# Two attention layers with deformable convolution, group norm and batch whitening

A Trainium2 kernel in raw Bass, and a series of changes to it. Each change is traced through the code, then its result is given.

The kernel takes 32 images through five stages, `A`, `B`, `C1`, `C2` and `C3`, software-pipelined so that one iteration works on several images; `order` fixes the sequence of steps and every engine queue walks it. Apart from the attention sums in `o`, matmul results pass through two PSUM rings: `dring`, filled by the tensor engine and drained by the vector engine under `d_full` and `d_read`, and `ering`, drained by the scalar engine under `e_full` and `e_read`. The sync queue moves constants, images and intermediates, and the gpsimd queue gathers the samples of the deformable convolution into `G`. After the image loop the tensor and vector engines alternate through `f_dve` and `f_pe` to turn the accumulated `sig` into the whitening weights `w2` and bias `b2`. A final loop applies these to the stored `x2_d`, two images at a time, and reuses `G` as its output buffer.

## The inputs

The reference program's inputs, by name, type and shape:

~~~text
x: float32 [32, 64, 32, 32]
L0_conv_wq: float32 [16, 64]
L0_conv_bq: float32 [16]
L0_conv_wk: float32 [16, 64]
L0_conv_bk: float32 [16]
L0_conv_wv: float32 [64, 64]
L0_conv_bv: float32 [64]
L0_conv_gamma: float32 [1]
L1_conv_mask_attention: float32 [2, 64, 24, 24]
L1_conv_w_tm: float32 [4, 64, 3, 3]
L1_conv_b_tm: float32 [4]
L1_conv_w_tr: float32 [2, 64, 3, 3]
L1_conv_b_tr: float32 [2]
L1_conv_w_deform: float32 [64, 64, 3, 3]
L1_conv_bn_gamma: float32 [64]
L1_conv_bn_beta: float32 [64]
L1_conv_bn_mean: float32 [64]
L1_conv_bn_var: float32 [64]
L2_conv_gn_w: float32 [64]
L2_conv_gn_b: float32 [64]
L2_conv_w_qkv: float32 [192, 64]
L2_conv_b_qkv: float32 [192]
L2_conv_w_proj: float32 [64, 64]
L2_conv_b_proj: float32 [64]
L3_conv_weight: float32 [1, 64, 1, 1]
L3_conv_bias: float32 [1, 64, 1, 1]
~~~

## The kernel

This version passes the check below. Parts that the changes do not touch are left out, as marked.

~~~python
from contextlib import ExitStack
import concourse.bass as bass
import numpy as np
from concourse import mybir
F32 = mybir.dt.float32
BF16 = mybir.dt.bfloat16
I32 = mybir.dt.int32
ALU = mybir.AluOpType
ACT = mybir.ActivationFunctionType
AX = mybir.AxisListType
IMAGES, C, H, W = 32, 64, 32, 32
PX = H * W
P = 128
TILES = PX // P
HALF = PX // 2
D = 16
HEADS = C // D
TAPS = 9
CORNERS = 4
PARTS = 6
ROWS = PARTS * D
MROW = ROWS
STACK = ROWS + 2
ONE = C
STAT_PARTS = (0, 0, 1, 1, 0, 2)
MOV_PARTS = (0, 1, 0, 1, 2, 0)
MAP_H, MAP_W = H + 1, W + 2
TABLE = MAP_H * MAP_W
EPS = 1e-5
GROUP = 16
STEPS = 5
REG = ((-1, -1, -1, 0, 0, 0, 1, 1, 1), (-1, 0, 1, -1, 0, 1, -1, 0, 1))
CONV_GROUPS = ((0, 1, 2), (3, 4), (5, 6), (7, 8))
OFFS = 2 * TAPS
SHIFT = {"A": 0, "B": 1, "C1": 2, "C2": 3, "C3": 4}
LAST_SHIFT = 4
D_STEPS = {"qk0": 1, "max0": 1, "offsets": 1, "deform": 1, "stat": 1, "qk2": 1, "max2": 1, "sums": 1, "proj": 1,
           "sigma": 1}
E_STEPS = {"v0": 1, "mrow0": 1, "exp0": 1, "xt": 1, "conv": 1, "turn": 2, "v2": 1, "mrow2": 1, "exp2": 1, "x2t": 1}
D_USES = {"A": 10, "B": 8, "C1": 34, "C2": 0, "C3": 4}
E_USES = {"A": 24, "B": 16, "C1": 10, "C2": 64, "C3": 2}
SPLITS, NEGS, NORMS, OFFSET_OPS, STAT_OPS = 3, 2, 3, 14, 23
class Image:
    def __init__(self, j, c):
        self.j, self.c = j, c
        self.parity = c % 2
        self.n = c if isinstance(j, int) else j * 2 + c
    def at(self, per_image, k):
        const = self.c * per_image + k
        return const if isinstance(self.j, int) else self.j * (2 * per_image) + const
    def at_own_parity(self, per_image, k):
        const = self.c // 2 * per_image + k
        return const if isinstance(self.j, int) else self.j * per_image + const
class Iteration:
# ... lines 55 to 66 left out
    def _count(self, ring, uses, name, args, use):
        const, slope = self.numbers[(ring, name, *args, use)] + 1, 0
        for s, sh in SHIFT.items():
            if isinstance(self.j, int):
                const += uses[s] * min(max(self.c - sh, 0), IMAGES)
            else:
                const += uses[s] * (self.c - sh)
                slope += 2 * uses[s]
        return const if isinstance(self.j, int) else self.j * slope + const
    def d(self, name, *args, use=0):
        return self._count("d", D_USES, name, args, use)
    def e(self, name, *args, use=0):
        return self._count("e", E_USES, name, args, use)
    def slot(self, ring, name, *args, use=0):
        return self.numbers[(ring, name, *args, use)] % 2
    def before(self):
        return Iteration(self.j, self.c - 1)
    def has_before(self, stage):
        return not isinstance(self.j, int) or 0 <= self.c - 1 - SHIFT[stage] < IMAGES
def wait(eng, sem, value):
    if not (isinstance(value, int) and value <= 0):
        eng.wait_ge(sem, value)
class Chain:
    def __init__(self, eng, sem, image, per_image, first=0):
        self.eng, self.sem, self.image, self.per_image, self.k = eng, sem, image, per_image, first
    def __call__(self, instruction):
        self.k += 1
        instruction.then_inc(self.sem, 1)
        self.eng.wait_ge(self.sem, self.image.at(self.per_image, self.k))
def order(image):
    s = []
    if "A" in image:
        s += [(0.0, "load"), (0.6, "qk0"), (0.61, "split0"), (0.62, "spread0"), (0.65, "v0", 0), (0.66, "v0", 1)]
        s += [(1.3 + 0.08 * t, "max0", t) for t in range(TILES)]
        s += [(1.95, "neg0"), (2.02, "mrow0", 0), (2.04, "mrow0", 1)]
        s += [(2.1 + 0.08 * u, "exp0", u // 2, u % 2) for u in range(16)]
        s += [(3.45, "pv0_end"), (3.46, "norm0"), (3.75, "shift0"), (3.7, "xt", 0), (3.72, "xt", 1), (3.74, "map"),
              (3.9, "conv", 0), (4.0, "conv", 1), (4.15, "offsets")]
    if "B" in image:
        s += [(t - 0.3, "gather", t) for t in range(TILES)]
        s += [(t + 0.1, "scale", t) for t in range(TILES)]
        s += [(t + 0.5, "turn", t) for t in range(TILES)]
        s += [(t + 0.85, "deform", t) for t in range(TILES)]
        s += [(t + 0.95, "relu", t) for t in range(TILES)]
    if "C1" in image:
        s += [(0.2, "stat"), (0.44, "qk2"), (0.45, "split2"), (0.46, "spread2"), (0.47, "v2", 0), (0.48, "v2", 1),
              (0.9, "keep")]
        s += [(2.0 + 0.17 * u, "max2", u // TILES, u % TILES) for u in range(32)]
        s += [(2.0 + 0.17 * (8 * h + 7) + 0.01, "neg2", h) for h in range(HEADS)]
        s += [(2.0 + 0.17 * (8 * h + 7) + 0.3 + 0.1 * b, "mrow2", h, b) for h in range(HEADS) for b in range(2)]
    if "C2" in image:
        s += [(4.3 + 0.054 * u, "exp2", u // 4, u % 4) for u in range(64)]
        s += [(7.95, "pv2_end")]
    if "C3" in image:
        s += [(0.02, "attended"), (0.12, "sums"), (0.4, "proj", 0), (0.41, "proj", 1), (0.42, "store"),
              (0.85, "x2t", 0), (0.86, "x2t", 1), (1.15, "sigma")]
    return sorted(s, key=lambda step: step[0])
def build(nc, a, out):
    with ExitStack() as ctx:
        def sb(name, shape, dt=F32):
            return ctx.enter_context(nc.sbuf_tensor(name, shape, dt))
        def sem(name):
            return ctx.enter_context(nc.semaphore(name))
        parts0_d = nc.dram_tensor("parts0_d", (2, 3, 2 * D, PX), BF16, kind="Internal").ap()
        parts2_d = nc.dram_tensor("parts2_d", (2, 3, 2 * C, PX), BF16, kind="Internal").ap()
        table_d = [nc.dram_tensor(f"table{p}_d", (TABLE, 2 * C), F32, kind="Internal").ap() for p in range(2)]
        x2_d = nc.dram_tensor("x2_d", (IMAGES, C, PX), F32, kind="Internal").ap()
# ... lines 134 to 177 left out
        G = sb("G", [P, 2, TAPS * CORNERS * C])
# ... lines 179 to 209 left out
        dring = [ctx.enter_context(nc.psum_tensor(f"dring{i}", [P, PX], F32)) for i in range(2)]
        ering = [ctx.enter_context(nc.psum_tensor(f"ering{i}", [P, HALF], F32)) for i in range(2)]
        o = ctx.enter_context(nc.psum_tensor("o", [P, PX], F32))
# ... lines 213 to 220 left out
        neg0_done, pv0_done, norm0_done, shifted = sem("neg0_done"), sem("pv0_done"), sem("norm0_done"), sem("shifted")
        map_out, offsets_done = sem("map_out"), sem("offsets_done")
        gathered = [sem("gathered0"), sem("gathered1")]
        scaled, x1_ready = sem("scaled"), sem("x1_ready")
        stat_done, kept_ready = sem("stat_done"), sem("kept_ready")
        split2, parts2_out, stacks2_in = sem("split2"), sem("parts2_out"), sem("stacks2_in")
        neg2_done, pv2_done, o2_read = sem("neg2_done"), sem("pv2_done"), sem("o2_read")
        normed2, x2_out = sem("normed2"), sem("x2_out")
        carried = sem("carried")
        f_dve, f_pe, f_hold = sem("f_dve"), sem("f_pe"), sem("f_hold")
        fin_in = [sem("fin_in0"), sem("fin_in1")]
        fin_out = [sem("fin_out0"), sem("fin_out1")]
        loads = (
            (identf, "identf"), (identb, "identb"), (wqk0, "wqk0"), (wv0, "wv0"), (w6, "w6"), (grid, "grid"),
            (gather_sel, "gather_sel"), (wqk2, "wqk2"), (wv2, "wv2"), (qscale, "qscale"), (group_mean, "group_mean"),
            (sum_sel, "sum_sel"), (wproj, "wproj"), (vecs, "vecs"), (w3row, "w3row"), (mask, "mask"), (wd, "wd"))
        D_ALL = IMAGES * sum(D_USES.values())
        def run(eng, steps):
            def iteration(it):
                for _, name, *args in it.steps:
                    if name in steps:
                        steps[name](it, *args)
            for c in range(LAST_SHIFT):
                iteration(Iteration(0, c))
            with eng.Fori(LAST_SHIFT // 2, IMAGES // 2) as j:
                for c in range(2):
                    iteration(Iteration(j, c))
            for c in range(IMAGES, IMAGES + LAST_SHIFT):
                iteration(Iteration(0, c))
        ones = (xin[ONE:ONE + 1, :, :], ha[ONE:ONE + 1, :], x2[ONE:ONE + 1, :], xc[ONE:ONE + 1, :, :],
                xl[ONE:ONE + 1, :], xr[ONE:ONE + 1, :], stat0[MROW:STACK, :], stat2[MROW:STACK, :, :, :])
        blanks = (xc[0:C, :, :], xl[0:C, :], xr[0:C, :], zeros[:], sig[:], stat_in[:], woff[:], w2[:], nothing[:])
        N_ONES = len(ones) + len(blanks)
        N_PREP = 18 + 24 + 15
        fin_src = [p2[:, b, 0:2, :].rearrange("p a n -> p (a n)") for b in range(2)]
        fin_dst = [G[:, b, 0:PX] for b in range(2)]
        x2_pairs = x2_d.rearrange("(m two) c n -> m (two c) n", two=2)
        out_pairs = out.rearrange("(m two) c h w -> m (two c) (h w)", two=2)
        block = ctx.enter_context(nc.Block())
        @block.sync
        def _(sp):
            for tile, name in loads:
                sp.dma_start(tile[:], a[name]).then_inc(s_w, 16)
            sp.wait_ge(s_ones, N_ONES)
            borders = [t.rearrange("(y x) c -> y x c", x=MAP_W) for t in table_d]
            for m in range(2):
                for y in (0, MAP_H - 1):
                    sp.dma_start(borders[m][y, :, :], zeros[0:MAP_W, :]).then_inc(s_border, 16)
            sp.wait_ge(s_border, 16 * 4)
            for m in range(2):
                for x in (0, MAP_W - 1):
                    sp.dma_start(borders[m][:, x, :], zeros[0:MAP_H, :]).then_inc(s_border, 16)
            sp.wait_ge(s_border, 16 * 8)
            def load(it):
                n = it.image["A"]
                wait(sp, norm0_done, n.at(NORMS, -NORMS))
                sp.dma_start(xin[0:C, n.parity, :], a["x"][bass.ds(n.n, 1), :, :].rearrange("o c n -> (o c) n"))\
                    .then_inc(x_in[n.parity], 16)
            def spread0(it):
# ... lines 280 to 288 left out
            def table(it):
                n = it.image["A"]
                sp.wait_ge(e_read, it.e("xt", 1))
                for b in range(2):
                    wait(sp, gathered[b], n.at(TILES // 2 * TAPS * 16, -TILES // 2 * TAPS * 16))
                rows = table_d[n.parity].rearrange("(y x) (s c) -> y x s c", x=MAP_W, s=2)
                for r in range(P // W):
                    for s in range(2):
                        y = r + 1 - s
                        to = rows[y:y + 4 * (TILES - 1) + 1:4, 1:W + 1, s, :]
                        sp.dma_start(to.rearrange("t x c -> x t c"), xt[W * r:W * r + W, :, :]).then_inc(map_out, 16)
            def spread2(it):
                n = it.image["C1"]
                sp.wait_ge(split2, n.at(SPLITS, SPLITS))
                sp.dma_start(parts2_d[n.parity].rearrange("t r n -> r t n"), parts2[:]).then_inc(parts2_out, 16)
                sp.wait_ge(parts2_out, n.at(16, 16))
                for b in range(PARTS):
                    for stack, part, at in ((mov2, MOV_PARTS[b], 0), (stat2, STAT_PARTS[b], C)):
                        src = parts2_d[n.parity, part, at:at + C, :].rearrange("(h d) n -> d h n", h=HEADS)
                        sp.dma_start(stack[D * b:D * b + D, n.parity, :, :], src).then_inc(stacks2_in, 16)
            def store(it):
                n = it.image["C3"]
                sp.wait_ge(d_read, it.d("proj", 1))
                sp.dma_start(x2_d[bass.ds(n.n, 1), :, :].rearrange("o c n -> (o c) n"), x2[0:C, :]).then_inc(x2_out, 16)
            run(sp, {"load": load, "spread0": spread0, "map": table, "spread2": spread2, "store": store})
            sp.wait_ge(x2_out, 16 * IMAGES)
            with sp.Fori(0, IMAGES // 4) as j:
                for b in range(2):
                    sp.wait_ge(d_full, j * 2 + (D_ALL + b - 1))
                    sp.dma_start(fin_src[b], x2_pairs[bass.ds(j * 2 + b, 1), :, :].rearrange("o c n -> (o c) n"))\
                        .then_inc(fin_in[b], 16)
                for b in range(2):
                    sp.wait_ge(d_read, j * 2 + (D_ALL + b + 1))
                    sp.dma_start(out_pairs[bass.ds(j * 2 + b, 1), :, :].rearrange("o c n -> (o c) n"), fin_dst[b])\
                        .then_inc(fin_out[b], 16)
            for b in range(2):
                sp.wait_ge(fin_out[b], 16 * IMAGES // 4)
        @block.gpsimd
        def _(pool):
            pool.wait_ge(s_ones, N_ONES)
            def gather(it, t):
                n = it.image["B"]
                if t == 0:
                    pool.wait_ge(offsets_done, n.at(OFFSET_OPS, OFFSET_OPS))
                    pool.wait_ge(map_out, n.at(8 * 16, 8 * 16))
                wait(pool, carried, n.at(TILES, t))
                wait(pool, scaled, n.at(2 * TILES, 2 * (t - 2) + 1))
                pool.tensor_tensor(nothing[:], nothing[:], nothing[:], ALU.add).then_inc(carried, 1)
                for k in range(TAPS):
                    pool.indirect_dma_start(
                        G[:, t % 2, CORNERS * C * k:CORNERS * C * (k + 1)], None, table_d[n.parity],
                        bass.IndirectOffsetOnAxis(idx[:, n.parity, t, k:k + 1], 0)).then_inc(gathered[t % 2], 16)
            run(pool, {"gather": gather})
        @block.vector
        def _(dve):
            def newton_rsqrt(step, v, y, t):
                step(dve.tensor_scalar(y.bitcast(I32), v.bitcast(I32), 1, None, ALU.logical_shift_right))
                step(dve.tensor_scalar(y.bitcast(I32), y.bitcast(I32), -1.0, float(0x5F3759DF), ALU.mult, ALU.add))
                for _ in range(3):
                    step(dve.scalar_tensor_tensor(t, y, v, y, ALU.mult, ALU.mult))
                    step(dve.tensor_scalar(t, t, -0.5, 1.5, ALU.mult, ALU.add))
                    step(dve.tensor_tensor(y, y, t, ALU.mult))
            def take(it, name, *args):
                dve.wait_ge(d_full, it.d(name, *args))
                return dring[it.slot("d", name, *args)]
            def split(it, name, n, parts, sem, rows, scale):
# ... lines 355 to 357 left out
                if scale is None:
                    step(dve.tensor_copy(parts[:, 0, :], slot))
                    dve.tensor_tensor(rs, slot, parts[:, 0, :], ALU.subtract).then_inc(d_read, 1)
                else:
                    step(dve.tensor_scalar(parts[:, 0, :], slot, scale, None, ALU.mult))
                    dve.scalar_tensor_tensor(rs, slot, scale, parts[:, 0, :], ALU.mult, ALU.subtract)\
                        .then_inc(d_read, 1)
                dve.wait_ge(d_read, it.d(name))
                step(dve.tensor_copy(parts[:, 1, :], rs))
                step(dve.tensor_tensor(parts[:, 2, :], rs, parts[:, 1, :], ALU.subtract))
            def split_l0(it):
                n = it.image["A"]
                wait(dve, parts0_out, n.at(16, 0))
                split(it, "qk0", n, parts0, split0, 2 * D, None)
            def max0(it, t):
                slot = take(it, "max0", t)
                dve.tensor_reduce(mx0[:, t:t + 1], slot[:], AX.X, ALU.max).then_inc(d_read, 1)
            def neg(it, last, sem, n, per_image, first, mx, to):
                dve.wait_ge(d_read, last)
                step = Chain(dve, sem, n, per_image, first)
                step(dve.tensor_scalar(to[:, :, 0], mx, -1.0, None, ALU.mult))
                step(dve.scalar_tensor_tensor(to[:, :, 1], mx, -1.0, to[:, :, 0], ALU.mult, ALU.subtract))
            def neg_l0(it):
                n = it.image["A"]
                if it.has_before("A"):
                    dve.wait_ge(e_full, it.before().e("mrow0", 1))
                neg(it, it.d("max0", TILES - 1), neg0_done, n, NEGS, 0, mx0[:], neg0[:])
            def norm0(it):
                n = it.image["A"]
                dve.wait_ge(pv0_done, n.at(16, 16))
                step = Chain(dve, norm0_done, n, NORMS)
                step(dve.reciprocal(r0[:], o[C:2 * C, :]))
                step(dve.scalar_tensor_tensor(r0[:], o[0:C, :], gamma, r0[:], ALU.mult, ALU.mult))
                step(dve.tensor_tensor(xc[0:C, n.parity, W:W + PX], r0[:], xin[0:C, n.parity, :], ALU.add))
            def offsets(it):
                n = it.image["A"]
                slot = take(it, "offsets").rearrange("p (t c) -> p t c", c=P)
                step = Chain(dve, offsets_done, n, OFFSET_OPS)
                dve.tensor_tensor(pos[:], slot[:, :, 0:OFFS], grid[:], ALU.add).then_inc(d_read, 1)
                dve.wait_ge(d_read, it.d("offsets"))
                step(dve.tensor_scalar(pos[:], pos[:], float(H + 1), 0.0, ALU.min, ALU.max))
                step(dve.tensor_copy(rnd[:], pos[:]))
# ... lines 400 to 414 left out
            def scale(it, t):
# ... lines 416 to 422 left out
                elif it.has_before("B"):
                    dve.wait_ge(e_full, it.before().e("turn", TILES + t - 2, use=1))
                step = Chain(dve, scaled, n, 2 * TILES, 2 * t)
                g = G[:, t % 2, :].rearrange("p (k c d) -> p k c d", k=TAPS, c=CORNERS)
# ... lines 427 to 430 left out
            def deform(it, t):
                n = it.image["B"]
                slot = take(it, "deform", t)
                wait(dve, x1_ready, n.at(TILES, t - 1))
                dve.scalar_tensor_tensor(y1[:, t % 2, :], slot[0:C, 0:P], bn[:, 1:2],
                                         xc[0:C, n.parity, W + t * P:W + (t + 1) * P], ALU.mult, ALU.add)\
                    .then_inc(d_read, 1)
            def stat(it):
                n = it.image["C1"]
                dve.wait_ge(x1_ready, n.at(TILES, TILES))
# ... lines 441 to 448 left out
                slot = take(it, "stat")
                dve.tensor_copy(gm[:, 0:2], slot[0:C, 0:2]).then_inc(d_read, 1)
                dve.wait_ge(d_read, it.d("stat"))
                step(dve.tensor_tensor(gm[:, 2:3], gm[:, 0:1], gm[:, 0:1], ALU.mult))
                step(dve.scalar_tensor_tensor(gm[:, 3:4], gm[:, 1:2], EPS, gm[:, 2:3], ALU.add, ALU.subtract))
# ... lines 454 to 457 left out
                if it.has_before("C1"):
                    dve.wait_ge(e_full, it.before().e("v2", 1))
                step(dve.tensor_scalar(ha[0:C, :], x1[:, n.parity, :], gm[:, 5:6], gm[:, 7:8], ALU.mult, ALU.add))
                assert step.k == STAT_OPS
            def split_l2(it):
                n = it.image["C1"]
                wait(dve, parts2_out, n.at(16, 0))
                split(it, "qk2", n, parts2, split2, P, qscale[:])
            def max2(it, h, t):
                slot = take(it, "max2", h, t)
                dve.tensor_reduce(mx2[:, h, t:t + 1], slot[:], AX.X, ALU.max).then_inc(d_read, 1)
            def neg_l2(it, h):
                n = it.image["C1"]
                if it.has_before("C1"):
                    dve.wait_ge(e_full, it.before().e("mrow2", h, 1))
                neg(it, it.d("max2", h, TILES - 1), neg2_done, n, NEGS * HEADS, NEGS * h, mx2[:, h, :], neg2[:, h])
            def sums(it):
                n = it.image["C3"]
                slot = take(it, "sums")
                if it.has_before("C3"):
                    dve.wait_ge(d_full, it.before().d("sigma"))
                dve.wait_ge(o2_read, n.at(1, 1))
                dve.reciprocal(r2[:], slot[:]).then_inc(d_read, 1)
                dve.wait_ge(d_read, it.d("sums"))
                dve.tensor_tensor(r2[:], r2[:], att[:], ALU.mult).then_inc(normed2, 1)
            def proj(it, b):
                n = it.image["C3"]
                slot = take(it, "proj", b)
                if b == 0:
                    dve.wait_ge(kept_ready, n.at(1, 1))
                    wait(dve, x2_out, n.at(16, 0))
                    if it.has_before("C3"):
                        dve.wait_ge(e_full, it.before().e("x2t", 1))
                cols = slice(b * HALF, (b + 1) * HALF)
                dve.scalar_tensor_tensor(x2[0:C, cols], slot[0:C, 0:HALF], b_proj, kept[:, n.parity, cols],
                                         ALU.add, ALU.add).then_inc(d_read, 1)
            def sigma(it):
                slot = take(it, "sigma")
                dve.tensor_tensor(sig[:], sig[:], slot[0:C, 0:P], ALU.add).then_inc(d_read, 1)
            for tile in ones:
                dve.memset(tile, 1.0).then_inc(s_ones, 1)
            for tile in blanks:
                dve.memset(tile, 0.0).then_inc(s_ones, 1)
            dve.wait_ge(s_w, 16 * len(loads))
            dve.wait_ge(s_ones, N_ONES)
            step = Chain(dve, s_prep, Image(0, 0), 0)
# ... lines 504 to 517 left out
            run(dve, {"split0": split_l0, "max0": max0, "neg0": neg_l0, "norm0": norm0, "offsets": offsets,
                      "scale": scale, "deform": deform, "stat": stat, "split2": split_l2, "max2": max2,
                      "neg2": neg_l2, "sums": sums, "proj": proj, "sigma": sigma})
            dve.wait_ge(d_read, D_ALL)
            step = Chain(dve, f_dve, Image(0, 0), 0)
            count = [0]
            small = dring[0]
            def product():
                count[0] += 1
                dve.wait_ge(f_pe, count[0])
            def hold(instruction):
                held[0] += 1
                instruction.then_inc(f_hold, 1)
                dve.wait_ge(f_hold, held[0])
            held = [0]
            hold(dve.tensor_scalar(mean[:], sig[:, C:C + 1], 1.0 / (IMAGES * PX), None, ALU.mult))
            step(dve.tensor_scalar(cov[:], sig[:, 0:C], 1.0 / (IMAGES * PX), None, ALU.mult))
            product()
            step(dve.tensor_copy(mrow[:], small[0:1, 0:C]))
            product()
            hold(dve.tensor_tensor(cov[:], cov[:], small[0:C, 0:C], ALU.subtract))
            hold(dve.scalar_tensor_tensor(cov[:], identf[0:C, 0:C], EPS, cov[:], ALU.mult, ALU.add))
            hold(dve.tensor_tensor(cov[:], cov[:], mask[:], ALU.mult))
            hold(dve.tensor_tensor(tmp[:], cov[:], identf[0:C, 0:C], ALU.mult))
            step(dve.tensor_reduce(tr[:, 0:1], tmp[:], AX.X, ALU.add))
            product()
            hold(dve.tensor_copy(tr[:, 1:2], small[0:C, 0:1]))
            hold(dve.reciprocal(tr[:, 2:3], tr[:, 1:2]))
            hold(dve.tensor_scalar(cov[:], cov[:], tr[:, 2:3], None, ALU.mult))
            newton_rsqrt(hold, tr[:, 1:2], tr[:, 2:3], tr[:, 3:4])
            step(dve.tensor_copy(pm[:], identf[0:C, 0:C]))
            for k in range(STEPS):
                product()
                step(dve.tensor_copy(pa[:], small[0:C, 0:C]))
                product()
                step(dve.tensor_copy(tmp[:], small[0:C, 0:C]))
                product()
                hold(dve.tensor_scalar(pm[:], pm[:], 1.5, None, ALU.mult))
                (step if k < STEPS - 1 else hold)(dve.scalar_tensor_tensor(pm[:], small[0:C, 0:C], -0.5, pm[:], ALU.mult, ALU.add))
            hold(dve.scalar_tensor_tensor(w2[0:C, 0:C], pm[:], tr[:, 2:3], w3row[:], ALU.mult, ALU.mult))
            step(dve.tensor_copy(w2[C:P, C:P], w2[0:C, 0:C]))
            product()
            hold(dve.tensor_tensor(b2[0:C, :], bias3, small[0:C, 0:1], ALU.subtract))
            step(dve.tensor_copy(b2[C:P, :], b2[0:C, :]))
            with dve.Fori(0, IMAGES // 4) as j:
                for b in range(2):
                    dve.wait_ge(d_full, j * 2 + (D_ALL + b + 1))
                    dve.wait_ge(fin_out[b], j * 16)
                    dve.tensor_scalar(fin_dst[b], dring[b][:], b2[:], None, ALU.add).then_inc(d_read, 1)
        @block.tensor
        def _(pe):
            def d_slot(it, name, *args):
                wait(pe, d_read, it.d(name, *args) + (-2))
                return dring[it.slot("d", name, *args)]
            def e_slot(it, name, *args, use=0):
                wait(pe, e_read, it.e(name, *args, use=use) + (-2))
                return ering[it.slot("e", name, *args, use=use)]
            def mm(to, lhsT, rhs, start=True, stop=True):
                return pe.matmul(to, lhsT, rhs, start=start, stop=stop)
            def halves(to, lhsT, rhs):
                for b in range(2):
                    last = mm(to[:, b * HALF:(b + 1) * HALF], lhsT, rhs[:, b * HALF:(b + 1) * HALF])
                return last
            def qk0(it):
                n = it.image["A"]
                pe.wait_ge(x_in[n.parity], n.at_own_parity(16, 16))
                halves(d_slot(it, "qk0")[0:2 * D, :], wqk0[:], xin[:, n.parity, :]).then_inc(d_full, 1)
            def v_l0(it, b):
                n = it.image["A"]
                slot = e_slot(it, "v0", b)
                for t in range(4):
                    px = (4 * b + t) * P
                    last = mm(slot[:, t * P:(t + 1) * P], xin[:, n.parity, px:px + P], wv0[:])
                last.then_inc(e_full, 1)
            def max0(it, t):
                n = it.image["A"]
                if t == 0:
                    pe.wait_ge(stacks0_in, n.at(2 * PARTS * 16, 2 * PARTS * 16))
                halves(d_slot(it, "max0", t), mov0[0:ROWS, t * P:(t + 1) * P], stat0[0:ROWS, :]).then_inc(d_full, 1)
            def mrow0(it, b):
                n = it.image["A"]
                slot = e_slot(it, "mrow0", b)
                pe.wait_ge(neg0_done, n.at(NEGS, NEGS))
                for t in range(4):
                    last = mm(slot[MROW:STACK, t * P:(t + 1) * P], neg0[:, 4 * b + t, :], identb[:])
                last.then_inc(e_full, 1)
            def pv0(it, t, b):
                pe.wait_ge(e_read, it.e("exp0", t, b))
                mm(o[:, b * HALF:(b + 1) * HALF], v0[:, t, :], p0[:, b, :], t == 0, t == TILES - 1)\
                    .then_inc(pv0_done, 1)
            def exp0(it, t, b):
                if t == 0 and b == 0:
                    pe.wait_ge(e_read, it.e("mrow0", 1))
                    done = it.image["C2"].at(1, 0) if "C2" in it.image else max(0, min(it.c - SHIFT["C2"], IMAGES))
                    wait(pe, o2_read, done)
                mm(e_slot(it, "exp0", t, b)[:], stat0[:, t * P:(t + 1) * P], mov0[:, b * HALF:(b + 1) * HALF])\
                    .then_inc(e_full, 1)
                if t or b:
                    pv0(it, t if b else t - 1, 1 - b)
            def pv0_end(it):
                pv0(it, TILES - 1, 1)
            def xt_step(it, b):
                n = it.image["A"]
                slot = e_slot(it, "xt", b)
                pe.wait_ge(norm0_done, n.at(NORMS, NORMS))
                for t in range(4):
                    at = W + (4 * b + t) * P
                    last = mm(slot[:, t * P:(t + 1) * P], xc[:, n.parity, at:at + P], identf[0:ONE + 1, :])
                last.then_inc(e_full, 1)
            def conv(it, b):
                n = it.image["A"]
                slot = e_slot(it, "conv", b)
                pe.wait_ge(shifted, n.at(2, 2))
                for k in range(3):
                    for g, taps in enumerate(CONV_GROUPS):
                        if k < len(taps):
# ... lines 634 to 636 left out
                            last = mm(slot[32 * g:32 * g + 32, :], woff[:, taps[k], :], src[:, at:at + HALF],
                                      k == 0, k == len(taps) - 1)
                last.then_inc(e_full, 1)
            def offsets(it):
                slot = d_slot(it, "offsets")
                pe.wait_ge(e_read, it.e("conv", 1))
                for t in range(TILES):
                    last = mm(slot[:, t * P:(t + 1) * P], cs[:, t * P:(t + 1) * P], gather_sel[:])
                last.then_inc(d_full, 1)
            def turn(it, t):
                n = it.image["B"]
# ... lines 648 to 658 left out
            def deform(it, t):
                slot = d_slot(it, "deform", t)
                pe.wait_ge(e_read, it.e("turn", t, use=1))
                for q in range(5):
                    k = P if q < 4 else C
                    last = mm(slot[0:C, 0:P], wd[0:k, q, :], ts[0:k, t % 2, q * P:(q + 1) * P], q == 0, q == 4)
                last.then_inc(d_full, 1)
            def stat(it):
                n = it.image["C1"]
                slot = d_slot(it, "stat")
                pe.wait_ge(stat_done, n.at(STAT_OPS, 6))
                mm(slot[:, 0:P], group_mean[:], stat_in[:]).then_inc(d_full, 1)
            def qk2(it):
                n = it.image["C1"]
                slot = d_slot(it, "qk2")
                pe.wait_ge(stat_done, n.at(STAT_OPS, STAT_OPS))
                halves(slot, wqk2[:], ha[:]).then_inc(d_full, 1)
            def v_l2(it, b):
                slot = e_slot(it, "v2", b)
                for t in range(4):
                    px = (4 * b + t) * P
                    last = mm(slot[:, t * P:(t + 1) * P], ha[:, px:px + P], wv2[:])
                last.then_inc(e_full, 1)
            def max2(it, h, t):
                n = it.image["C1"]
                if h == 0 and t == 0:
                    pe.wait_ge(stacks2_in, n.at(2 * PARTS * 16, 2 * PARTS * 16))
                halves(d_slot(it, "max2", h, t), mov2[0:ROWS, n.parity, h, t * P:(t + 1) * P],
                       stat2[0:ROWS, n.parity, h, :]).then_inc(d_full, 1)
            def mrow2(it, h, b):
                n = it.image["C1"]
                slot = e_slot(it, "mrow2", h, b)
                pe.wait_ge(neg2_done, n.at(NEGS * HEADS, NEGS * (h + 1)))
                for t in range(4):
                    last = mm(slot[MROW:STACK, t * P:(t + 1) * P], neg2[:, h, 4 * b + t, :], identb[:])
                last.then_inc(e_full, 1)
            def pv2(it, w):
                n = it.image["C2"]
                pe.wait_ge(e_read, it.e("exp2", w, HEADS - 1))
                t, b = w // 2, w % 2
                for h in range(HEADS):
                    last = mm(o[32 * h:32 * h + 32, b * HALF:(b + 1) * HALF], va[:, n.parity, t, 32 * h:32 * h + 32],
                              p2[:, w % 2, h, :], t == 0, t == TILES - 1)
                last.then_inc(pv2_done, 1)
# ... lines 703 to 713 left out
            def pv2_end(it):
                pv2(it, 15)
            def sums(it):
                n = it.image["C3"]
                slot = d_slot(it, "sums")
                pe.wait_ge(o2_read, n.at(1, 1))
                halves(slot, sum_sel[:], att[:]).then_inc(d_full, 1)
            def proj(it, b):
                n = it.image["C3"]
                slot = d_slot(it, "proj", b)
                pe.wait_ge(normed2, n.at(1, 1))
                mm(slot[0:C, 0:HALF], wproj[:], r2[:, b * HALF:(b + 1) * HALF]).then_inc(d_full, 1)
            def x2t_step(it, b):
                slot = e_slot(it, "x2t", b)
                pe.wait_ge(d_read, it.d("proj", 1))
                for t in range(4):
                    px = (4 * b + t) * P
                    last = mm(slot[:, t * P:(t + 1) * P], x2[:, px:px + P], identf[0:ONE + 1, :])
                last.then_inc(e_full, 1)
            def sigma(it):
                slot = d_slot(it, "sigma")
                pe.wait_ge(e_read, it.e("x2t", 1))
                for t in range(TILES):
                    last = mm(slot[0:C, 0:P], x2t[:, t, 0:C], x2t[:, t, :], t == 0, t == TILES - 1)
                last.then_inc(d_full, 1)
# ... lines 739 to 747 left out
            def product(rows, cols, lhsT, rhs):
                k[0] += 1
                pe.wait_ge(f_dve, k[0])
                mm(small[0:rows, 0:cols], lhsT, rhs).then_inc(f_pe, 1)
# ... lines 752 to 760 left out
            with pe.Fori(0, IMAGES // 4) as j:
                for b in range(2):
                    pe.wait_ge(fin_in[b], j * 16 + 16)
                    pe.wait_ge(d_read, j * 2 + (D_ALL + b - 1))
                    halves(dring[b], w2[:], fin_src[b]).then_inc(d_full, 1)
        @block.scalar
        def _(act):
            def take(it, name, *args, use=0):
                act.wait_ge(e_full, it.e(name, *args, use=use))
                return ering[it.slot("e", name, *args, use=use)]
            def v_l0(it, b):
                n = it.image["A"]
                slot = take(it, "v0", b)
                wait(act, pv0_done, n.at(16, 0))
                act.activation(v0[:, 4 * b:4 * b + 4, :].rearrange("p t c -> p (t c)"), slot[:], ACT.Copy)\
                    .then_inc(e_read, 1)
            def mrow0(it, b):
                slot = take(it, "mrow0", b)
                act.activation(mov0[MROW:STACK, b * HALF:(b + 1) * HALF], slot[MROW:STACK, :], ACT.Copy)\
                    .then_inc(e_read, 1)
            def exp0(it, t, b):
                n = it.image["A"]
                slot = take(it, "exp0", t, b)
                wait(act, pv0_done, n.at(16, 2 * t + b - 1))
                act.activation(p0[:, b, :], slot[:], ACT.Exp).then_inc(e_read, 1)
            def shift0(it):
                n = it.image["A"]
                act.wait_ge(norm0_done, n.at(NORMS, NORMS))
                if it.has_before("A"):
                    act.wait_ge(e_full, it.before().e("conv", 1))
                rows = slice(1, H + 1)
                mid, left, right = (x.rearrange("c (y x) -> c y x", x=W) for x in (xc[0:C, n.parity, :], xl[0:C, :], xr[0:C, :]))
                act.activation(left[:, rows, 1:W], mid[:, rows, 0:W - 1], ACT.Copy).then_inc(shifted, 1)
                act.activation(right[:, rows, 0:W - 1], mid[:, rows, 1:W], ACT.Copy).then_inc(shifted, 1)
            def xt_step(it, b):
                n = it.image["A"]
                slot = take(it, "xt", b).rearrange("p (t c) -> p t c", c=P)
                wait(act, map_out, n.at(8 * 16, 0))
                act.activation(xt[:, 4 * b:4 * b + 4, :], slot[:, :, 0:C], ACT.Copy).then_inc(e_read, 1)
            def conv(it, b):
                slot = take(it, "conv", b)
                if it.has_before("A"):
                    act.wait_ge(d_full, it.before().d("offsets"))
                act.wait_ge(split0, it.image["A"].at(SPLITS, SPLITS))
                if "C1" in it.image:
                    act.wait_ge(split2, it.image["C1"].at(SPLITS, SPLITS))
                act.activation(cs[:, b * HALF:(b + 1) * HALF], slot[:], ACT.Copy).then_inc(e_read, 1)
            def turn(it, t):
                slot = take(it, "turn", t)
                if t >= 2:
                    act.wait_ge(d_full, it.d("deform", t - 2))
                elif it.has_before("B"):
                    act.wait_ge(d_full, it.before().d("deform", TILES + t - 2))
                act.activation(ts[:, t % 2, 0:4 * P], slot[:], ACT.Copy).then_inc(e_read, 1)
                slot = take(it, "turn", t, use=1)
                act.activation(ts[0:C, t % 2, 4 * P:5 * P], slot[0:C, 0:P], ACT.Copy).then_inc(e_read, 1)
            def relu(it, t):
                n = it.image["B"]
                act.wait_ge(d_read, it.d("deform", t))
                if t == 0:
                    wait(act, stat_done, n.at(STAT_OPS, -STAT_OPS))
                    wait(act, kept_ready, n.at(1, -1))
                act.activation(x1[:, n.parity, t * P:(t + 1) * P], y1[:, t % 2, :], ACT.Relu, bias=bn[:, 3:4])\
                    .then_inc(x1_ready, 1)
            def keep(it):
                n = it.image["C1"]
                if "C3" in it.image:
                    act.wait_ge(d_read, it.d("proj", 1))
                act.wait_ge(x1_ready, n.at(TILES, TILES))
                act.activation(kept[:, n.parity, :], x1[:, n.parity, :], ACT.Copy).then_inc(kept_ready, 1)
            def v_l2(it, b):
                n = it.image["C1"]
                slot = take(it, "v2", b)
                wait(act, pv2_done, n.at(16, -16))
                act.activation(va[:, n.parity, 4 * b:4 * b + 4, :].rearrange("p t c -> p (t c)"), slot[:], ACT.Copy)\
                    .then_inc(e_read, 1)
            def mrow2(it, h, b):
                n = it.image["C1"]
                slot = take(it, "mrow2", h, b)
                act.activation(mov2[MROW:STACK, n.parity, h, b * HALF:(b + 1) * HALF], slot[MROW:STACK, :], ACT.Copy)\
                    .then_inc(e_read, 1)
            def exp2(it, w, h):
                n = it.image["C2"]
                slot = take(it, "exp2", w, h)
                wait(act, pv2_done, n.at(16, w - 1))
                act.activation(p2[:, w % 2, h, :], slot[:], ACT.Exp).then_inc(e_read, 1)
            def attended(it):
                n = it.image["C3"]
                act.wait_ge(pv2_done, n.at(16, 16))
                wait(act, normed2, n.at(1, 0))
                act.activation(att[:], o[:], ACT.Copy).then_inc(o2_read, 1)
            def x2t_step(it, b):
                slot = take(it, "x2t", b)
                if it.has_before("C3"):
                    act.wait_ge(d_full, it.before().d("sigma"))
                act.activation(x2t[:, 4 * b:4 * b + 4, :].rearrange("p t c -> p (t c)"), slot[:], ACT.Copy)\
                    .then_inc(e_read, 1)
            act.wait_ge(s_w, 16 * len(loads))
            act.wait_ge(s_ones, N_ONES)
            act.wait_ge(s_prep, N_PREP)
            run(act, {"v0": v_l0, "mrow0": mrow0, "exp0": exp0, "shift0": shift0, "xt": xt_step, "conv": conv,
                      "turn": turn, "relu": relu, "keep": keep, "v2": v_l2, "mrow2": mrow2, "exp2": exp2,
                      "attended": attended, "x2t": x2t_step})
def constants():
    f = np.float32
# ... lines 866 to 918 left out
def kernel(**inputs):
# ... lines 920 to 924 left out
    args = {k[3:]: nc.dram_tensor(k, v.shape, mybir.dt.from_np(v.dtype), kind="ExternalInput").ap()
            for k, v in arrays.items()}
    out = nc.dram_tensor("out", (IMAGES, C, H, W), F32, kind="ExternalOutput").ap()
# ... lines 928 to 931 left out
~~~

## The check

Each version is built for the chip and then run in the instruction-level simulator with its race detector on. The run must end, and the outputs must be finite and agree with the reference within bounds. A version can fail by a data race (a PSUM bank conflict among them), a semaphore race, a deadlock, NaN or inf, wrong values, a read of memory that it has not written, or a refusal by the build. The simulator fills memory that was never written with NaN and refuses most reads of bytes that still belong to an earlier tile.

## Change 1, to the kernel above

~~~diff
--- before.py
+++ after.py
@@ -233,7 +233,7 @@
         loads = (
             (identf, "identf"), (identb, "identb"), (wqk0, "wqk0"), (wv0, "wv0"), (w6, "w6"), (grid, "grid"),
             (gather_sel, "gather_sel"), (wqk2, "wqk2"), (wv2, "wv2"), (qscale, "qscale"), (group_mean, "group_mean"),
-            (sum_sel, "sum_sel"), (wproj, "wproj"), (vecs, "vecs"), (w3row, "w3row"), (mask, "mask"), (wd, "wd"))
+            (sum_sel, "sum_sel"), (wproj, "wproj"), (vecs, "vecs"), (mask, "mask"), (wd, "wd"))
         D_ALL = IMAGES * sum(D_USES.values())
         def run(eng, steps):
             def iteration(it):
@@ -261,6 +261,7 @@
         def _(sp):
             for tile, name in loads:
                 sp.dma_start(tile[:], a[name]).then_inc(s_w, 16)
+            sp.dma_start(w3row[:], a["w3row"]).then_inc(x2_out, 16)
             sp.wait_ge(s_ones, N_ONES)
             borders = [t.rearrange("(y x) c -> y x c", x=MAP_W) for t in table_d]
             for m in range(2):
@@ -311,7 +312,7 @@
                 sp.wait_ge(d_read, it.d("proj", 1))
                 sp.dma_start(x2_d[bass.ds(n.n, 1), :, :].rearrange("o c n -> (o c) n"), x2[0:C, :]).then_inc(x2_out, 16)
             run(sp, {"load": load, "spread0": spread0, "map": table, "spread2": spread2, "store": store})
-            sp.wait_ge(x2_out, 16 * IMAGES)
+            sp.wait_ge(x2_out, 16 + 16 * IMAGES)
             with sp.Fori(0, IMAGES // 4) as j:
                 for b in range(2):
                     sp.wait_ge(d_full, j * 2 + (D_ALL + b - 1))
@@ -485,7 +486,7 @@
                 slot = take(it, "proj", b)
                 if b == 0:
                     dve.wait_ge(kept_ready, n.at(1, 1))
-                    wait(dve, x2_out, n.at(16, 0))
+                    dve.wait_ge(x2_out, n.at(16, 16))
                     if it.has_before("C3"):
                         dve.wait_ge(e_full, it.before().e("x2t", 1))
                 cols = slice(b * HALF, (b + 1) * HALF)
@@ -554,6 +555,7 @@
                 product()
                 hold(dve.tensor_scalar(pm[:], pm[:], 1.5, None, ALU.mult))
                 (step if k < STEPS - 1 else hold)(dve.scalar_tensor_tensor(pm[:], small[0:C, 0:C], -0.5, pm[:], ALU.mult, ALU.add))
+            dve.wait_ge(x2_out, 16)
             hold(dve.scalar_tensor_tensor(w2[0:C, 0:C], pm[:], tr[:, 2:3], w3row[:], ALU.mult, ALU.mult))
             step(dve.tensor_copy(w2[C:P, C:P], w2[0:C, 0:C]))
             product()
~~~

The load of `w3row` leaves `loads` and now increments `x2_out`, with the `x2_out` waits in `proj` and before the sync queue's final loop raised by 16 and a new wait before `w2` is formed. Two things are to be checked: whether each wait on `x2_out` names a count that only the intended transfers can complete, and whether `w3row` has landed before any instruction reads it.

`x2_out` now receives 16 from the load of `w3row` and 16 from each of 32 stores. `proj` for image n waits for `n.at(16, 16)`, which is 16n + 16. At that wait the load and the stores of images 0 to n - 1 may have been issued. The store of image n has not, because `store` first waits on `d_read` for `it.d("proj", 1)`, an increment that the same image's `proj` makes later. The load and those n stores sum to exactly 16n + 16, so no later transfer can fill the count. The sync queue's `16 + 16 * IMAGES` is 528, the load plus 32 stores.

`loads` keeps 16 entries, and `16 * len(loads)` follows it to 256. The first `proj` on the vector engine waits for 16 while the load is the only transfer able to raise `x2_out`, so `w3row` has landed there. The instruction that forms `w2` comes later on the same queue, and `dve.wait_ge(x2_out, 16)` in front of it asks for a count already seen.

Verdict: it passes the check.

Result: the version passed the check.

## Change 2, to the kernel above

~~~diff
--- before.py
+++ after.py
@@ -559,11 +559,15 @@
             product()
             hold(dve.tensor_tensor(b2[0:C, :], bias3, small[0:C, 0:1], ALU.subtract))
             step(dve.tensor_copy(b2[C:P, :], b2[0:C, :]))
-            with dve.Fori(0, IMAGES // 4) as j:
+            def last(j, b):
+                dve.wait_ge(d_full, j * 2 + (D_ALL + b + 1))
+                dve.tensor_scalar(fin_dst[b], dring[b][:], b2[:], None, ALU.add).then_inc(d_read, 1)
+            for b in range(2):
+                last(0, b)
+            with dve.Fori(1, IMAGES // 4) as j:
                 for b in range(2):
-                    dve.wait_ge(d_full, j * 2 + (D_ALL + b + 1))
                     dve.wait_ge(fin_out[b], j * 16)
-                    dve.tensor_scalar(fin_dst[b], dring[b][:], b2[:], None, ALU.add).then_inc(d_read, 1)
+                    last(j, b)
         @block.tensor
         def _(pe):
             def d_slot(it, name, *args):
~~~

The first pass of the vector engine's final loop is peeled off through a helper `last`, without a `fin_out` wait, and the remaining loop starts at 1 and waits on `fin_out` before `d_full`. Two things are to be checked: whether the peeled writes to `fin_dst` follow every earlier access of those bytes of `G`, and whether the remaining passes wait for the matching counts of `fin_out` and `d_full`.

In the version it starts from, the first trip waited for `fin_out[b]` at `j * 16` with j = 0, a count of zero that any state satisfies. The peeled calls `last(0, b)` drop only that. They still stand behind `dve.wait_ge(d_read, D_ALL)`, with `D_ALL` = 32 × 56 = 1792, behind all 19 `product()` waits, and behind `d_full` at `D_ALL + b + 1`. The writes to `G[:, b, 0:PX]` therefore follow earlier accesses through the same orderings.

`Fori(1, IMAGES // 4)` runs j = 1 to 7, so with the peeled pair each b is written 8 times. Before pass j the sync queue can have issued at most j stores from `fin_dst[b]`; store j + 1 needs the `d_read` increment of this very write. Waiting for 16j thus means that all j stores have landed. The tensor engine adds one to `d_full` per `halves`, so `j * 2 + (D_ALL + b + 1)` is the matmul of pass j into `dring[b]`. Both waits precede the write, and their mutual order changes neither count.

Verdict: it passes the check.

Result: the version passed the check.

## Change 3, to the kernel above

~~~diff
--- before.py
+++ after.py
@@ -546,14 +546,14 @@
             hold(dve.tensor_scalar(cov[:], cov[:], tr[:, 2:3], None, ALU.mult))
             newton_rsqrt(hold, tr[:, 1:2], tr[:, 2:3], tr[:, 3:4])
             step(dve.tensor_copy(pm[:], identf[0:C, 0:C]))
-            for k in range(STEPS):
+            for _ in range(STEPS):
                 product()
                 step(dve.tensor_copy(pa[:], small[0:C, 0:C]))
                 product()
                 step(dve.tensor_copy(tmp[:], small[0:C, 0:C]))
                 product()
                 hold(dve.tensor_scalar(pm[:], pm[:], 1.5, None, ALU.mult))
-                (step if k < STEPS - 1 else hold)(dve.scalar_tensor_tensor(pm[:], small[0:C, 0:C], -0.5, pm[:], ALU.mult, ALU.add))
+                step(dve.scalar_tensor_tensor(pm[:], small[0:C, 0:C], -0.5, pm[:], ALU.mult, ALU.add))
             hold(dve.scalar_tensor_tensor(w2[0:C, 0:C], pm[:], tr[:, 2:3], w3row[:], ALU.mult, ALU.mult))
             step(dve.tensor_copy(w2[C:P, C:P], w2[0:C, 0:C]))
             product()
~~~

The last update of `pm` in the `STEPS` loop now increments and waits on `f_dve` through `step`, as the earlier ones do, instead of `f_hold` through `hold`. Two things are to be checked: whether the write of `pm` is complete before the instruction that forms `w2` reads it, and whether each `f_dve` count awaited by `product` on the tensor engine stands for the operands of that product.

`step` increments `f_dve` and then waits for its own count, exactly as `hold` does with `f_hold`. The last update of `pm` is therefore complete before the instruction that forms `w2` starts, and the shorter `f_hold` sequence stays consistent because `held` counts only its own calls.

On the tensor engine, product number k waits for `f_dve` at k. Before the loop the vector engine makes 4 steps (`cov`, `mrow`, `tr`, `pm`) and 3 products. In the version it starts from, four trips of 3 steps and a last trip of 2 bring the count to 18, and the copy into `w2[C:P, C:P]` is step 19, directly before the nineteenth `product()`. That product yields `small[0:C, 0:1]`, which corrects `bias3` with the new weights.

Now the fifth trip also makes 3 steps, so the update of `pm` is step 19 and the copy is step 20. The nineteenth product is released once `pm` is done, while `w2[0:C, 0:C]` is still to be written by the next vector instruction. The tensor engine's read of `w2` is not ordered behind that write.

Verdict: it fails with a data race.

Result: the version failed with a data race.

~~~text
RaceCondition: Single-core race (core 0)
READ(w2) without proper synchronization with prior op WRITE(w2) which is DVE instruction #4246, but this READ is only synchronized with DVE instructions through #4245.
Prior Instruction I-4667 : DVE TensorScalarPtr wait:S[f_dve]>=19 out=[dt.float32@w2_set:[[128, 64], [1, 64]]] in=[dt.float32@pm_set:[[64, 64], [1, 64]], dt.float32@tr_set+2:[[4, 64], [1, 1]], dt.float32@w3row_set:[[64, 64], [1, 64]]] op0=AluOpType.mult reverse0=False op1=AluOpType.mult reverse1=False apply_transpose=False is_tensor_scalar_addr=False is_scalar_tensor_tensor=True is_tensor_tensor_scan=False negate_second_output=False  update:S[f_hold]++1
[cut]
~~~

## Change 4, to the kernel above

~~~diff
--- before.py
+++ after.py
@@ -847,7 +847,8 @@
             def attended(it):
                 n = it.image["C3"]
                 act.wait_ge(pv2_done, n.at(16, 16))
-                wait(act, normed2, n.at(1, 0))
+                if it.has_before("C3"):
+                    act.wait_ge(d_full, it.before().d("proj", 1))
                 act.activation(att[:], o[:], ACT.Copy).then_inc(o2_read, 1)
             def x2t_step(it, b):
                 slot = take(it, "x2t", b)
~~~

In `attended`, the wait on `normed2` before `att` is overwritten is replaced by a wait on `d_full` for the previous image's second `proj` step. Two things are to be checked: whether that `d_full` count implies that the previous image's reads of `att` by both the tensor and vector engines are complete, and whether `has_before` and `before` select the right count for every image in `C3`.

`att` has two readers per image: `halves(slot, sum_sel[:], att[:])` on the tensor engine and the vector multiply that increments `normed2`. For image n - 1, `proj` on the tensor engine waits for `normed2` at n, so the vector read is complete before its matmul. The `sums` matmuls stand earlier on that queue, and the Trainium skill's page "TensorE: Matmul & The Clock Gate" states that matmuls complete in program order. The `d_full` increment of `proj` 1 follows both reads.

Inside the loop `has_before` is always true. For image 0, in iteration 4, `before()` names iteration 3, which has no `C3` image. `_count` then gives at most 30 + 16 + 34 - 4 + 56 = 132, and iterations 0 to 3 make 40 + 24 + 68 = 132 increments, so the wait needs nothing from iteration 4. For every later image, `before()` is the iteration of image n - 1; in the tail, c = 32 to 35 gives previous images 27 to 30, all accepted by `has_before`.

Verdict: it passes the check.

Result: the version passed the check.

## Change 5, to the kernel above

~~~diff
--- before.py
+++ after.py
@@ -109,7 +109,7 @@
         s += [(t + 0.85, "deform", t) for t in range(TILES)]
         s += [(t + 0.95, "relu", t) for t in range(TILES)]
     if "C1" in image:
-        s += [(0.2, "stat"), (0.44, "qk2"), (0.45, "split2"), (0.46, "spread2"), (0.47, "v2", 0), (0.48, "v2", 1),
+        s += [(0.2, "stat"), (0.21, "qk2"), (0.45, "split2"), (0.46, "spread2"), (0.47, "v2", 0), (0.48, "v2", 1),
               (0.9, "keep")]
         s += [(2.0 + 0.17 * u, "max2", u // TILES, u % TILES) for u in range(32)]
         s += [(2.0 + 0.17 * (8 * h + 7) + 0.01, "neg2", h) for h in range(HEADS)]
@@ -546,14 +546,14 @@
             hold(dve.tensor_scalar(cov[:], cov[:], tr[:, 2:3], None, ALU.mult))
             newton_rsqrt(hold, tr[:, 1:2], tr[:, 2:3], tr[:, 3:4])
             step(dve.tensor_copy(pm[:], identf[0:C, 0:C]))
-            for k in range(STEPS):
+            for _ in range(STEPS):
                 product()
                 step(dve.tensor_copy(pa[:], small[0:C, 0:C]))
                 product()
                 step(dve.tensor_copy(tmp[:], small[0:C, 0:C]))
                 product()
                 hold(dve.tensor_scalar(pm[:], pm[:], 1.5, None, ALU.mult))
-                (step if k < STEPS - 1 else hold)(dve.scalar_tensor_tensor(pm[:], small[0:C, 0:C], -0.5, pm[:], ALU.mult, ALU.add))
+                step(dve.scalar_tensor_tensor(pm[:], small[0:C, 0:C], -0.5, pm[:], ALU.mult, ALU.add))
             hold(dve.scalar_tensor_tensor(w2[0:C, 0:C], pm[:], tr[:, 2:3], w3row[:], ALU.mult, ALU.mult))
             step(dve.tensor_copy(w2[C:P, C:P], w2[0:C, 0:C]))
             product()
~~~

The `qk2` step moves from 0.44 to 0.21 in `order`, and the last update of `pm` signals `f_dve` through `step` instead of `f_hold` through `hold`. Two things are to be checked: whether the `d_read` counts still show which `dring` slot has been read when `qk2` and `proj` share the ring, and whether each `f_dve` count awaited by `product` stands for that product's operands.

With both `C1` and `C3` in an iteration, the tensor engine now fills `dring` in the order `sums`, `stat`, `qk2`, `proj` 0, `proj` 1. The vector engine drains `sums`, `stat`, `proj` 0, `proj` 1 and only at 0.45 `split2`. With B uses before the iteration, `it.d("qk2")` is B + 3, but `proj` supplies `d_read` increments B + 3 and B + 4.

`split` writes `rs` in an instruction that raises `d_read` to B + 5, and `dve.wait_ge(d_read, it.d(name))` asks only for B + 3. It passes at once, and `step(dve.tensor_copy(parts[:, 1, :], rs))` reads `rs` unordered. The Trainium skill's page "VectorE: DVE Perf Modes" states that queue order does not make this safe. `proj` 1 also overwrites the slot of `qk2` once `proj` 0 brings B + 3; that spoils values, compared only at the end.

The `pm` update is a second fault: it becomes `f_dve` step 19 and the `w2` copy step 20, while the nineteenth product waits for 19. That code follows the image loop, so `rs` is met first.

Verdict: it fails with a data race.

Result: the version failed with a data race.

~~~text
RaceCondition: Single-core race (core 0)
READ(rest) without proper synchronization with prior op WRITE(rest) which is DVE instruction #442, but this READ is only synchronized with DVE instructions through #441.
Prior Instruction I-3076 : DVE TensorScalarPtr wait:S[split2]>=R[DVE_tmp_3073] out=[dt.float32@rest_set:[[1024, 128], [1, 1024]]] in=[dt.float32@dring0_set:[[1024, 128], [1, 1024]], dt.float32@qscale_set:[[1, 128], [1, 1]], dt.bfloat16@parts2_set:[[3072, 128], [1, 1024]]] op0=AluOpType.mult reverse0=False op1=AluOpType.subtract reverse1=False apply_transpose=False is_tensor_scalar_addr=False is_scalar_tensor_tensor=True is_tensor_tensor_scan=False negate_second_output=False  update:S[d_read]++1
[cut]
~~~
